# A change to a kernel

A Trainium2 kernel in Tile. Each change is traced through the code before it is run; then its result is given, and at the end why.

## The inputs

From the reference program:

~~~python
kernel_name = 'mk_conv_preact_d2_conv_nhwc128_a2a4be'
~~~

The reference program's inputs, by name, type and shape:

~~~text
x: float32 [1, 256, 256, 128]
L0_conv_ln_scale: float32 [128]
L0_conv_ln_bias: float32 [128]
L0_conv_Wq: float32 [128, 128]
L0_conv_Wk: float32 [128, 128]
L0_conv_Wv: float32 [128, 128]
L0_conv_Wb: float32 [128, 4]
L0_conv_Wg: float32 [128, 128]
L0_conv_Wo: float32 [128, 128]
L1_conv_w_in: float32 [512, 128]
L1_conv_conv_w: float32 [256, 1, 3, 3]
L1_conv_conv_b: float32 [256]
L1_conv_x_proj_w: float32 [4, 40, 256]
L1_conv_dt_w: float32 [4, 256, 8]
L1_conv_dt_b: float32 [4, 256]
L1_conv_A_logs: float32 [1024, 16]
L1_conv_Ds: float32 [1024]
L1_conv_ln_w: float32 [256]
L1_conv_ln_b: float32 [256]
L1_conv_w_out: float32 [128, 256]
~~~

## The kernel

This version passes the check below. Parts that the changes do not touch are left out, as marked.

~~~python
import math
from contextlib import ExitStack
import numpy as np
import concourse.bass as bass
import concourse.tile as tile
from concourse import mybir
from concourse._compat import with_exitstack
F32 = mybir.dt.float32
AF = mybir.ActivationFunctionType
ALU = mybir.AluOpType
AX = mybir.AxisListType
PSUM = bass.MemoryType.PSUM
ds = bass.ds
P = 128
N = 256
NT = N * N
C = 128
H, HD = 4, 32
DI = 256
NH = DI // P
DS = 16
DR = 8
KD = 4
RC = DR + DS
T = 512
BLK = 2048
NB = NT // BLK
SPB = BLK // T
EPS = 1e-5
def bcast(ap, axis, shape):
    return ap.unsqueeze(axis).to_broadcast(shape)
class Consts:
    pass
def load_consts(tc, pool, io):
    nc = tc.nc
    c = Consts()
    c.ident = pool.tile([P, P], F32, name="ident")
    nc.sync.dma_start(out=c.ident, in_=io["c_ident"])
    c.group = pool.tile([P, P], F32, name="group")
    nc.sync.dma_start(out=c.group, in_=io["c_group"])
    c.eps = pool.tile([P, 1], F32, name="eps")
    nc.vector.memset(c.eps, EPS)
    c.gn1 = pool.tile([P, 2], F32, name="gn1")
    c.gn2 = pool.tile([P, 2], F32, name="gn2")
    return c
def finish_group_stats(tc, pool, psum, c, stats, gn):
    nc = tc.nc
    mv = pool.tile([P, 2], F32, name="mv")
    nc.vector.bn_aggr(mv, stats)
    ps = psum.tile([P, 2], F32, name="gps")
    nc.tensor.matmul(ps[:, 0:1], c.group, mv[:, 0:1], start=True, stop=True)
    nc.vector.tensor_copy(gn[:, 0:1], ps[:, 0:1])
    d = pool.tile([P, 1], F32, name="d")
    nc.vector.tensor_tensor(d, mv[:, 0:1], gn[:, 0:1], ALU.subtract)
    t = pool.tile([P, 1], F32, name="t")
    nc.vector.scalar_tensor_tensor(t, d, d, mv[:, 1:2], ALU.mult, ALU.add)
    ps2 = psum.tile([P, 2], F32, name="gps")
    nc.tensor.matmul(ps2[:, 0:1], c.group, t, start=True, stop=True)
    sd = pool.tile([P, 1], F32, name="sd")
    nc.scalar.activation(sd, ps2[:, 0:1], AF.Sqrt, bias=c.eps)
    nc.vector.reciprocal(gn[:, 1:2], sd)
def group_stats(tc, io, c):
    nc = tc.nc
    x = io["x"].rearrange("b h w c -> (b h w) c")
    with tc.tile_pool(name="a_sb", bufs=3) as sb, tc.tile_pool(name="a_st", bufs=1) as one, tc.tile_pool(
        name="a_ps", bufs=3, space=PSUM
    ) as psum, tc.tile_pool(name="a_ps1", bufs=1, space=PSUM) as psum1:
        stats = one.tile([P, NT // T, 6], F32, name="stats")
        for b in range(NB):
            xb = sb.tile([P, BLK // P, C], F32, name="xb")
            nc.sync.dma_start(out=xb, in_=x[b * BLK : (b + 1) * BLK, :].rearrange("(j p) c -> p j c", p=P))
            xt = sb.tile([P, BLK], F32, name="xt")
            for s in range(SPB):
                ps = psum.tile([P, T], F32, name="ps")
# ... lines 75 to 80 left out
def pair_norm(tc, io, c):
    nc = tc.nc
    with tc.tile_pool(name="b_w", bufs=1) as wp, tc.tile_pool(name="b_io", bufs=3) as iop, tc.tile_pool(
        name="b_sb", bufs=3
    ) as sb, tc.tile_pool(name="b_cen", bufs=4, space=PSUM) as pcen, tc.tile_pool(
        name="b_ps", bufs=2, space=PSUM
    ) as psum:
        center = wp.tile([P, P], F32, name="center")
        nc.sync.dma_start(out=center, in_=io["c_center"])
        mean = wp.tile([P, P], F32, name="mean")
        nc.sync.dma_start(out=mean, in_=io["c_mean"])
        wb = wp.tile([P, H], F32, name="wb")
        nc.sync.dma_start(out=wb, in_=io["Wb"])
        lns = wp.tile([P, 2], F32, name="lns")
# ... lines 95 to 97 left out
        off = psum.tile([P, T], F32, name="var")
        nc.tensor.matmul(off[:, 0:1], center, c.gn1[:, 0:1], start=True, stop=True)
        cb = wp.tile([P, 1], F32, name="cb")
        nc.vector.tensor_scalar(cb, off[:, 0:1], -1.0, None, ALU.mult)
        n = NT // T
        xts, zns, bis, cens, sqs, rss, cs = {}, {}, {}, {}, {}, {}, {}
        def load(b):
            if b < NB:
                xts[b] = iop.tile([P, BLK], F32, name="xt")
                nc.sync.dma_start(out=xts[b], in_=io["xT"][:, b * BLK : (b + 1) * BLK])
        def part(i):
            return i // SPB, slice(i % SPB * T, (i % SPB + 1) * T)
        def centered(i):
            b, cs = part(i)
            if i % SPB == 0:
                load(b + 2)
            cens[i] = pcen.tile([P, T], F32, name="cen")
            nc.tensor.matmul(cens[i], center, xts[b][:, cs], start=True, stop=True)
            sqs[i] = sb.tile([P, T], F32, name="sq")
            nc.scalar.activation(sqs[i], cens[i], AF.Square, bias=cb)
        def deviation(i):
            var = psum.tile([P, T], F32, name="var")
            nc.tensor.matmul(var, mean, sqs.pop(i), start=True, stop=True)
            rs = rss[i] = sb.tile([P, T], F32, name="rs")
            nc.scalar.activation(rs, var, AF.Ln, bias=c.eps)
            nc.scalar.activation(rs, rs, AF.Exp, scale=-0.5)
        def scaled(i):
            b, cs = part(i)
            if i % SPB == 0:
                zns[b] = iop.tile([P, BLK], F32, name="zn")
                bis[b] = iop.tile([H, BLK], F32, name="bi")
            zr = sb.tile([P, T], F32, name="zr")
            nc.vector.scalar_tensor_tensor(zr, cens.pop(i), cb, rss.pop(i), ALU.add, ALU.mult)
            nc.gpsimd.tensor_scalar(zns[b][:, cs], zr, lns[:, 0:1], lns[:, 1:2], ALU.mult, ALU.add)
        def biased(i):
            b, cs = part(i)
            pb = psum.tile([P, T], F32, name="pb")
            nc.tensor.matmul(pb[0:H, :], wb, zns[b][:, cs], start=True, stop=True)
            nc.vector.tensor_copy(bis[b][:, cs], pb[0:H, :])
            if i % SPB == SPB - 1:
                nc.sync.dma_start(out=io["znT"][:, b * BLK : (b + 1) * BLK], in_=zns.pop(b))
                nc.sync.dma_start(out=io["bias"][:, b * BLK : (b + 1) * BLK], in_=bis.pop(b))
        with tc.manual_schedule():
            load(0)
            load(1)
            for i in range(n + 3):
                for ahead, step in enumerate((centered, deviation, scaled, biased)):
                    if 0 <= i - ahead < n:
                        step(i - ahead)
                if i == 0:
                    nc.scalar.preload_act_table_set("natural_log_exp_and_others")
def attention(tc, io, c):
    nc = tc.nc
    NJ = N // P
    GB = 4
    RB = BLK // N
    with tc.tile_pool(name="c_w", bufs=1) as wp, tc.tile_pool(name="c_io", bufs=2) as iop, tc.tile_pool(
        name="c_sb", bufs=2
    ) as sb, tc.tile_pool(name="c_a", bufs=4) as ap, tc.tile_pool(
        name="c_pj", bufs=1, space=PSUM
    ) as pj, tc.tile_pool(name="c_sc", bufs=2, space=PSUM) as pscore, tc.tile_pool(
        name="c_tp", bufs=2, space=PSUM
    ) as ptr, tc.tile_pool(name="c_o", bufs=1, space=PSUM) as po:
        w = {}
        for name in ("Wq", "Wk", "Wv", "Wg", "Wo"):
            w[name] = wp.tile([P, P], F32, name=name)
            nc.sync.dma_start(out=w[name], in_=io[name])
        bias = wp.tile([P, NJ, H, N], F32, name="bias")
        for jt in range(NJ):
            for h in range(H):
                nc.sync.dma_start(
                    out=bias[:, jt, h, :],
                    in_=io["bias"][h].rearrange("(t j k) -> t j k", t=NJ, k=N)[jt],
                )
        with tc.For_i(0, NB // GB, 1, name="rows") as it:
            zts, xts, gates, x1s, sts, qkvs, ats, gos, ans = {}, {}, {}, {}, {}, {}, {}, {}, {}
            def block(g):
                zts[g] = iop.tile([P, BLK], F32, name="zt")
                nc.sync.dma_start(out=zts[g], in_=io["znT"][:, ds(it * (GB * BLK) + g * BLK, BLK)])
                xts[g] = iop.tile([P, BLK], F32, name="xt")
                nc.sync.dma_start(out=xts[g], in_=io["xT"][:, ds(it * (GB * BLK) + g * BLK, BLK)])
                gates[g] = iop.tile([P, BLK], F32, name="gate")
                for s in range(SPB):
                    cs = slice(s * T, (s + 1) * T)
                    pg = pj.tile([P, T], F32, name="pj")
                    nc.tensor.matmul(pg, w["Wg"], zts[g][:, cs], start=True, stop=True)
                    nc.scalar.activation(gates[g][:, cs], pg, AF.Sigmoid)
                x1s[g] = iop.tile([P, BLK], F32, name="x1")
                sts[g] = iop.tile([P, SPB, 6], F32, name="st")
            def project(g, s):
                zt = zts[g]
                cs = slice(s * T, (s + 1) * T)
                pq = pj.tile([P, T], F32, name="pj")
                nc.tensor.matmul(pq, w["Wq"], zt[:, cs], start=True, stop=True)
                qs = sb.tile([P, T], F32, name="qs")
                nc.scalar.activation(qs, pq, AF.Copy, scale=1.0 / math.sqrt(HD))
                pk = pj.tile([P, T], F32, name="pj")
                nc.tensor.matmul(pk, w["Wk"], zt[:, cs], start=True, stop=True)
                kt = sb.tile([P, T], F32, name="kt")
                nc.vector.tensor_copy(kt, pk)
                pv = pj.tile([P, T // P, P], F32, name="pj")
                for m in range(T // P):
                    nc.tensor.matmul(
                        pv[:, m, :], zt[:, s * T + m * P : s * T + (m + 1) * P], w["Wv"], start=True, stop=True
                    )
                v = sb.tile([P, T // P, P], F32, name="v")
                nc.vector.tensor_copy(v, pv)
                qkvs[g, s] = qs, kt, v
            def scores(g, s, r):
                qs, kt, _ = qkvs[g, s]
                sc = [ap.tile([P, H, N], F32, name="sc") for _ in range(NJ)]
                nm = [ap.tile([P, H], F32, name="nm") for _ in range(NJ)]
                for hh in range(H // 2):
                    ps = pscore.tile([P, 2, T], F32, name="ps")
                    for jt in range(NJ):
                        for e in range(2):
                            hs = slice((hh * 2 + e) * HD, (hh * 2 + e + 1) * HD)
                            nc.tensor.matmul(
                                ps[:, e, jt * N : (jt + 1) * N],
                                qs[hs, r * N + jt * P : r * N + (jt + 1) * P],
                                kt[hs, r * N : (r + 1) * N],
                                start=True,
                                stop=True,
                            )
                    for e in range(2):
                        h = hh * 2 + e
                        for jt in range(NJ):
                            nc.vector.tensor_tensor_reduce(
                                sc[jt][:, h, :],
                                ps[:, e, jt * N : (jt + 1) * N],
                                bias[:, jt, h, :],
                                -1.0,
                                3.0e38,
                                ALU.add,
                                ALU.min,
                                nm[jt][:, h : h + 1],
                            )
                ans[g, s, r] = []
                for jt in range(NJ):
                    ex = ap.tile([P, H, N], F32, name="ex")
                    sm = ap.tile([P, H], F32, name="sm")
                    for h in range(H):
                        nc.scalar.activation(
                            ex[:, h, :],
                            sc[jt][:, h, :],
                            AF.Exp,
                            scale=-1.0,
                            bias=nm[jt][:, h : h + 1],
                            accum_out=sm[:, h : h + 1],
                        )
                    rs = ap.tile([P, H], F32, name="rs")
                    nc.vector.reciprocal(rs, sm)
                    an = ap.tile([P, H, N], F32, name="an")
                    nc.gpsimd.tensor_tensor(an, ex, bcast(rs, 2, [P, H, N]), ALU.mult)
                    ans[g, s, r].append(an)
            def turn(g, s, r):
                at = sb.tile([P, H, NJ, N], F32, name="at")
                for jt, an in enumerate(ans.pop((g, s, r))):
                    for hh in range(H // 2):
                        tp = ptr.tile([P, 2, NJ, P], F32, name="tp")
                        for h in range(2):
                            for k in range(NJ):
                                nc.tensor.transpose(
                                    tp[:, h, k, :], an[:, hh * 2 + h, k * P : (k + 1) * P], c.ident
                                )
                        to = at[:, hh * 2 : hh * 2 + 2, :, jt * P : (jt + 1) * P]
                        if hh:
                            nc.vector.tensor_copy(to, tp)
                        else:
                            nc.scalar.copy(to, tp)
                return at
            def values(at, go, g, s, r):
                v = qkvs[g, s][2]
                pso = po.tile([P, N], F32, name="pso")
                for h in range(H):
                    hs = slice(h * HD, (h + 1) * HD)
                    for k in range(NJ):
                        nc.tensor.matmul(
                            pso[hs, :], v[:, r * NJ + k, hs], at[:, h, k, :], start=(k == 0), stop=(k == NJ - 1)
                        )
                g0 = s * T + r * N
                nc.vector.tensor_tensor(go[:, r * N : (r + 1) * N], pso, gates[g][:, g0 : g0 + N], ALU.mult)
            def residual(go, g, s):
                cs = slice(s * T, (s + 1) * T)
                pw = pj.tile([P, T], F32, name="pj")
                nc.tensor.matmul(pw, w["Wo"], go, start=True, stop=True)
                nc.vector.tensor_tensor(x1s[g][:, cs], pw, xts[g][:, cs], ALU.add)
                nc.vector.bn_stats(sts[g][:, s, :], x1s[g][:, cs])
            rows = [(g, s, r) for g in range(GB) for s in range(SPB) for r in range(T // N)]
            def begin(g, s, r):
                if s == 0 and r == 0:
                    block(g)
                if r == 0:
                    project(g, s)
                scores(g, s, r)
            begin(*rows[0])
            for n, (g, s, r) in enumerate(rows):
                if n + 1 < len(rows):
                    begin(*rows[n + 1])
                if r == 0:
                    gos[g, s] = sb.tile([P, T], F32, name="go")
                at = turn(g, s, r)
                values(at, gos[g, s], g, s, r)
                if r == T // N - 1:
                    residual(gos.pop((g, s)), g, s)
                    if s == SPB - 1:
                        nc.sync.dma_start(out=io["x1T"][:, ds(it * (GB * BLK) + g * BLK, BLK)], in_=x1s[g])
                        nc.sync.dma_start(
                            out=io["stats2"][:, ds(it * (GB * SPB * 6) + g * SPB * 6, SPB * 6)],
                            in_=sts[g].rearrange("p a b -> p (a b)"),
                        )
    with tc.tile_pool(name="c_st", bufs=1) as one, tc.tile_pool(name="c_ps", bufs=1, space=PSUM) as psum1:
        stats = one.tile([P, NT // T * 6], F32, name="stats")
        nc.sync.dma_start(out=stats, in_=io["stats2"])
        finish_group_stats(tc, one, psum1, c, stats, c.gn2)
def conv(tc, io, c):
    nc = tc.nc
    R = 8
    RT = R * N
    QJ = T // P
    corners = (0, 2, 6, 8)
    others = (1, 3, 4, 5, 7)
    with tc.tile_pool(name="d_w", bufs=1) as wp, tc.tile_pool(name="d_in", bufs=2) as inp, tc.tile_pool(
        name="d_sb", bufs=2
    ) as sb, tc.tile_pool(name="d_out", bufs=2) as op, tc.tile_pool(name="d_ps", bufs=3, space=PSUM) as psum, tc.tile_pool(
        name="d_pd", bufs=1, space=PSUM
    ) as pdp:
        win = wp.tile([P, DI], F32, name="win")
        nc.sync.dma_start(out=win, in_=io["w_inT"][:, 0:DI])
        w4 = wp.tile([P, 4, DI], F32, name="w4")
# ... lines 328 to 330 left out
        cw = wp.tile([P, 9, NH], F32, name="cw")
        nc.sync.dma_start(out=cw, in_=io["conv_wT"].rearrange("t (h p) -> p t h", p=P))
        cb = wp.tile([P, NH], F32, name="cb")
        nc.sync.dma_start(out=cb, in_=io["conv_b"].rearrange("(h p) -> p h", p=P))
        xpc = wp.tile([P, NH, KD * RC], F32, name="xpc")
        nc.sync.dma_start(out=xpc, in_=io["x_proj_c"].rearrange("(h p) r -> p h r", p=P))
        xpb = wp.tile([P, NH, KD * DS], F32, name="xpb")
        nc.sync.dma_start(out=xpb, in_=io["x_proj_b"].rearrange("(h p) r -> p h r", p=P))
        dsk = wp.tile([P, KD, DI], F32, name="dsk")
        nc.sync.dma_start(out=dsk.rearrange("p k d -> p (k d)"), in_=io["Ds"].partition_broadcast(P))
        sk = wp.tile([P, DI], F32, name="sk")
        nc.vector.tensor_reduce(sk, dsk.rearrange("p k d -> p d k"), AX.X, ALU.add)
        for b in range(N // R):
# ... lines 344 to 346 left out
            raw = inp.tile([P, R + 2, N], F32, name="raw")
# ... lines 348 to 351 left out
            pad = inp.tile([P, R + 2, N + 2], F32, name="pad")
# ... lines 353 to 367 left out
            xi = inp.tile([P, NH, R + 2, N + 2], F32, name="xi")
            nc.gpsimd.memset(xi[:, :, :, 0:1], 0.0)
            nc.gpsimd.memset(xi[:, :, :, N + 1 : N + 2], 0.0)
            for r in range(0, R + 2, rr):
                for h in range(NH):
                    rows = min(rr, R + 2 - r)
                    pi = psum.tile([P, T], F32, name="ps").rearrange("p (r w) -> p r w", w=N)[:, 0:rows, :]
# ... lines 375 to 378 left out
            xk = op.tile([P, RT // P, DI], F32, name="xk")
            y0 = op.tile([P, RT // P, DI], F32, name="y0")
            bk = op.tile([P, KD, RT // P, DS], F32, name="bk")
            dc = op.tile([P, RT], F32, name="dc")
            for q in range(RT // T):
                qs = slice(q * QJ, (q + 1) * QJ)
                xc = sb.tile([P, NH, T], F32, name="xc")
                for h in range(NH):
                    ps = psum.tile([P, T], F32, name="ps")
# ... lines 388 to 396 left out
                    acc = sb.tile([P, T], F32, name="acc")
# ... lines 398 to 407 left out
                    sg = sb.tile([P, T], F32, name="sg")
                    nc.scalar.activation(sg, acc, AF.Sigmoid, bias=cb[:, h : h + 1])
                    nc.vector.scalar_tensor_tensor(xc[:, h, :], acc, cb[:, h : h + 1], sg, ALU.add, ALU.mult)
                pd = pdp.tile([P, T], F32, name="pd")
# ... lines 412 to 416 left out
                pb = pdp.tile([P, QJ, KD * DS], F32, name="pb")
# ... lines 418 to 423 left out
                pt = pdp.tile([P, QJ, DI], F32, name="pt")
# ... lines 425 to 435 left out
def swap(tc, io, src, dst):
    nc = tc.nc
    B = 128
    Q = 16
    PR = KD // 2 * RC
    s = io[src].rearrange("p (i h w) -> i p h w", h=B, w=N)
    d = io[dst].rearrange("p (w i h) -> i p w h", i=N // B, h=B)
    with tc.tile_pool(name=f"s_{dst}", bufs=1) as sb:
        for j in range(N // B):
            a = sb.tile([P, B, B], F32, name="a")
# ... lines 446 to 451 left out
            o = sb.tile([P, B, B], F32, name="o")
            for n, q in enumerate(range(0, B, Q)):
# ... lines 454 to 458 left out
                for i in range(N // B):
                    nc.scalar.dma_start(
                        out=d[i, :, j * B + q : j * B + q + Q, :], in_=o[i * PR : (i + 1) * PR, q : q + Q, :]
                    )
def turned(nc, c, out, in_, start, stop):
    nc.tensor.matmul(out, in_, c.ident, is_transpose=True, start=start, stop=stop, skip_group_check=True)
def scans(tc, io, c):
    nc = tc.nc
    TB = 1024
    NJ = TB // P
    LAG = 3
    HS = 6
    DA = 6
    LOOP = 18 if N == 256 else 6
    PB = T // DI
    with tc.tile_pool(name="e_w", bufs=1) as wp, tc.tile_pool(name="e_1", bufs=1) as sb1, tc.tile_pool(
        name="e_2", bufs=2
    ) as sb2, tc.tile_pool(name="e_ps", bufs=1, space=PSUM) as psum:
        dtw = wp.tile([P, KD, DI], F32, name="dtw")
        nc.sync.dma_start(out=dtw[0:DR], in_=io["dt_wT"])
        nc.sync.dma_start(out=dtw[DR : DR + 1].rearrange("o k d -> o (k d)"), in_=io["dt_b"].rearrange("(o k) d -> o (k d)", o=1))
        A = wp.tile([P, KD * NH, DS], F32, name="A")
# ... lines 481 to 483 left out
        state = wp.tile([P, DS, NH], F32, name="state")
        def ring(name, n, shape, pool=wp):
            return [pool.tile(shape, F32, name=f"{name}{i}") for i in range(n)]
        DJ = NJ // 2
# ... lines 488 to 502 left out
        def mm():
            count[0] += 1
            return mms[count[0] % 2]
        class Scan:
            def __init__(self, x, k):
                self.x, self.k = x, k
                self.across = k % 2 == 1
                self.back = k >= 2
                rows = io["dcT" if self.across else "dc0"][self.back * RC : (self.back + 1) * RC, :]
                self.dt, self.C = rows[0:DR], rows[DR:RC]
        class Block:
            def __init__(self, S, b, it=0):
                self.S, self.b, self.it = S, b, it
                self.n = S.x * (NT // TB) + b
                self.delta, self.dxt, self.bt = (r[b % 2] for r in (deltas, dxts, bts))
                self.y, self.xk, self.dt = ybs[0], xks[0], dts[0]
                self.pieces = None
                self.free, self.started = set(), set()
            def where(self, unit=1):
                n = TB // unit
                if self.S.back:
                    return ds((NT - TB * (self.b + 1)) // unit - self.it * (LOOP * n), n)
                return ds(self.b * n + self.it * (LOOP * n), n)
            def rows(self, of):
                if not self.S.across:
                    return of[self.where(), :].rearrange("(j p) c -> p j c", p=P)
                of = of.rearrange("(g p w) c -> p g w c", p=P, w=N)
                return of[:, :, self.where(N), :].rearrange("p g w c -> p g (w c)")
            def slot(self, j):
                G, W = N // P, TB // N
                return (j % G) * W + j // G if self.S.across else j
            def as_rows(self, tile):
                return tile.rearrange("p (g w) c -> p g (w c)", g=N // P) if self.S.across else tile
            def in_order(self, tile, i, n):
                G, W = N // P, TB // N
                if self.S.across:
                    return tile.rearrange("p (g w) c -> p w g c", g=G)[:, i * W // n : (i + 1) * W // n]
                return tile[:, i * NJ // n : (i + 1) * NJ // n, :].rearrange("p (w g) c -> p w g c", g=G)
            def load(self):
                nc.sync.dma_start(out=self.dt[0:DR, :], in_=self.S.dt[:, self.where()])
            def load_tokens(self):
                nc.sync.dma_start(out=self.as_rows(self.bt), in_=self.rows(io["bk"][self.S.k]))
                nc.sync.dma_start(out=self.as_rows(self.xk), in_=self.rows(io["xk"]))
            def advance(self, now, after):
                if self.pieces is None:
                    self.pieces = begin(self)
                while self.pieces and self.pieces[0][:2] <= (now, after):
                    _, _, f, *args = self.pieces.pop(0)
                    f(*args)
        def begin(B):
            k = B.S.k
            B.pu, B.e = {}, None
            def rate(h):
                if B.e is None:
                    B.e = sb1.tile([P, NH, TB], F32, name="e")
                pu = B.pu[h] = mm()
                for q in range(0, TB, T):
                    nc.tensor.matmul(
                        pu[:, q : q + T],
                        dtw[0 : DR + 1, k, h * P : (h + 1) * P],
                        B.dt[0 : DR + 1, q : q + T],
                        start=True,
                        stop=True,
                    )
            def size(h):
                nc.scalar.activation(B.e[:, h, :], B.pu[h], AF.Abs)
            def exp():
                nc.scalar.activation(B.e, B.e, AF.Exp, scale=-1.0)
            def log():
                B.lw = sb1.tile([P, NH, TB], F32, name="lw")
                nc.scalar.activation(B.lw, B.e, AF.Ln, bias=1.0)
            def one_plus():
                B.w = sb1.tile([P, NH, TB], F32, name="w")
                nc.scalar.activation(B.w, B.e, AF.Identity, bias=1.0)
            def rest():
                nc.scalar.activation(B.w, B.w, AF.Identity, scale=-1.0, bias=1.0)
            def less(h):
                nc.gpsimd.tensor_tensor(B.lw[:, h, :], B.lw[:, h, :], B.w[:, h, :], ALU.add)
            def log1p(h):
                nc.gpsimd.tensor_tensor(B.lw[:, h, :], B.lw[:, h, :], B.e[:, h, :], ALU.add)
            def softplus(h):
                nc.vector.scalar_tensor_tensor(B.delta[:, h, :], B.pu[h], 0.0, B.lw[:, h, :], ALU.max, ALU.add)
            def turn_rate(i):
                B.pt = mm().rearrange("p (j d) -> p j d", d=DI)
                for j in range(NJ // 2):
                    for h in range(NH):
                        at = (i * NJ // 2 + j) * P
                        nc.tensor.transpose(B.pt[:, j, h * P : (h + 1) * P], B.delta[:, h, at : at + P], c.ident)
            def times_x(i):
                G = N // P
                nc.vector.tensor_tensor(
                    B.dxt[:, i * NJ // 2 : (i + 1) * NJ // 2, :].rearrange("p (w g) c -> p w g c", g=G),
                    B.pt.rearrange("p (w g) c -> p w g c", g=G),
                    B.in_order(B.xk, i, 2),
                    ALU.mult,
                )
# ... lines 599 to 620 left out
        def fetch(B, m):
            nc.sync.dma_start(out=ccs[m % 4], in_=B.S.C[m : m + 1, B.where()].partition_broadcast(P))
        def scale(B, m, h):
            dg, bu = dgs[m % 4], bus[m % 4]
            for j in range(h * DJ // 2, (h + 1) * DJ // 2):
                nc.scalar.activation(dg[:, j, :], c.ident, AF.Copy, scale=B.bt[:, B.slot(j), m : m + 1])
                at = B.slot(DJ + j)
                nc.scalar.activation(bu[:, j, :], B.dxt[:, DJ + j, :], AF.Copy, scale=B.bt[:, at, m : m + 1])
        def decay(B, m, h):
            da = das[((B.n * DS + m) * NH + h) % DA]
            nc.scalar.activation(da, B.delta[:, h, :], AF.Exp, scale=A[:, B.S.k * NH + h, m : m + 1])
        def turn(B, m, h):
            d1 = B.d1 = mm()
            dg, bu = dgs[m % 4], bus[m % 4]
            hc = slice(h * P, (h + 1) * P)
            for j in range(DJ):
                nc.tensor.matmul(d1[:, j * P : (j + 1) * P], B.dxt[:, j, hc], dg[:, j, :], start=True, stop=True)
            for j in range(DJ, NJ):
                nc.tensor.transpose(d1[:, j * P : (j + 1) * P], bu[:, j - DJ, hc], c.ident)
            d1s.append(d1)
        d1s = []
        def recur(B, m, h):
            hs = hss[(B.n * DS + m) % HS]
            o, d0, d1 = hs[:, h, :], das[((B.n * DS + m) * NH + h) % DA], d1s.pop(0)
            if B.S.back:
                o, d0, d1 = o[:, ::-1], d0[:, ::-1], d1[:, ::-1]
            nc.vector.tensor_tensor_scan(o, d0, d1, state[:, m, h : h + 1], ALU.mult, ALU.add)
            last = 0 if B.S.back else TB - 1
            nc.vector.tensor_copy(state[:, m, h : h + 1], hs[:, h, last : last + 1])
            nc.gpsimd.tensor_tensor(hs[:, h, :], hs[:, h, :], ccs[m % 4], ALU.mult)
        waiting = []
        def collect(B, m, h, j):
            g, r = divmod(B.slot(j), PB)
            first = m == 0 and h == 0 and g not in B.started
            turned(
                nc,
                c,
                pys[g][:, r, h * P : (h + 1) * P],
                hss[(B.n * DS + m) % HS][:, h, j * P : (j + 1) * P],
                first,
                m == DS - 1,
            )
            B.started.add(g)
        def collect_some(most):
            for x in list(waiting):
                if most == 0:
                    break
                B, _, _, j = x
                if B.slot(j) // PB in B.free:
                    waiting.remove(x)
                    collect(*x)
                    most -= 1
        def evict(B, after, part):
            n = NJ // PB // 2
            for g in range(part * n, (part + 1) * n):
                to = B.y[:, g * PB : (g + 1) * PB, :]
                nc.vector.tensor_tensor(to, to, pys[g], ALU.add)
                if after:
                    after.free.add(g)
            if part == 1:
                nc.sync.dma_start(out=B.rows(io["y"]), in_=B.as_rows(B.y))
        U = NH * DS
        share = {6: 0, 7: 8, 8: 0, 18: 3, 20: 3, 22: 5, 24: 5}
        def body(blocks, before, after):
            own = len(blocks)
            at_hand = dict(enumerate(blocks + after))
            if before:
                at_hand[-1] = before
                before.free = before.started = set(range(NJ // PB))
                d1s[:] = [mms[count[0] % 2]]
            def at(u):
                x, s = divmod(u, U)
                return (at_hand[x], *divmod(s, NH)) if x in at_hand else None
            def do(f, u):
                if at(u):
                    f(*at(u))
# ... lines 697 to 709 left out
            for x, B in enumerate(blocks):
                nxt = at_hand.get(x + 1)
                for s in range(U):
# ... lines 713 to 724 left out
                    if at(u - LAG * NH):
                        waiting.extend((*at(u - LAG * NH), j) for j in range(NJ))
                    collect_some(len(waiting) if s == LAG * NH - 1 else share.get(s, 10))
                    if x - 1 in at_hand and s in (6, 8):
                        evict(at_hand[x - 1], B, (s - 6) // 2)
# ... lines 730 to 737 left out
            if not after:
                waiting.extend((*at(u), j) for u in range(own * U - LAG * NH, own * U) for j in range(NJ))
                collect_some(len(waiting))
                for part in range(2):
                    evict(blocks[-1], None, part)
            assert not waiting
        n = NT // TB
        passes = (n - 2) // LOOP
        first = (n - passes * LOOP) // 4 * 2
        order = [Scan(x, k) for x, k in enumerate((0, 2, 1, 3))]
        for x, S in enumerate(order):
# ... lines 749 to 765 left out
def output(tc, io, c):
    nc = tc.nc
    out = io["out"].rearrange("b h w c -> (b h w) c")
    TB = 1024
    NJ = TB // P
    QJ = T // P
    with tc.tile_pool(name="f_w", bufs=1) as wp, tc.tile_pool(name="f_in", bufs=3) as inp, tc.tile_pool(
        name="f_sb", bufs=2
    ) as sb, tc.tile_pool(name="f_ps", bufs=2, space=PSUM) as psum, tc.tile_pool(
        name="f_po", bufs=1, space=PSUM
    ) as po:
        wz = wp.tile([P, DI], F32, name="wz")
        nc.sync.dma_start(out=wz, in_=io["w_inT"][:, DI : 2 * DI])
        wo = wp.tile([P, NH, C], F32, name="wo")
        nc.sync.dma_start(out=wo, in_=io["w_outT"].rearrange("(h p) c -> p h c", p=P))
        ln = wp.tile([P, 2, NH], F32, name="ln")
        nc.sync.dma_start(out=ln[:, 0, :], in_=io["ln_w"].rearrange("(h p) -> p h", p=P))
        nc.sync.dma_start(out=ln[:, 1, :], in_=io["ln_b"].rearrange("(h p) -> p h", p=P))
        for b in range(NT // TB):
            cols = slice(b * TB, (b + 1) * TB)
            xt = inp.tile([P, TB], F32, name="xt")
            nc.sync.dma_start(out=xt, in_=io["x1T"][:, cols])
            y = inp.tile([P, NJ, DI], F32, name="y")
            nc.sync.dma_start(out=y, in_=io["y"][cols, :].rearrange("(j p) c -> p j c", p=P))
            xn = sb.tile([P, TB], F32, name="xn")
            nc.vector.tensor_scalar(xn, xt, c.gn2[:, 0:1], c.gn2[:, 1:2], ALU.subtract, ALU.mult)
            st = sb.tile([P, NJ, 6], F32, name="st")
            mv = sb.tile([P, NJ, 2], F32, name="mv")
# ... lines 794 to 796 left out
            sd = sb.tile([P, NJ], F32, name="sd")
            nc.scalar.activation(sd, mv[:, :, 1], AF.Sqrt, bias=c.eps)
            rs = sb.tile([P, NJ], F32, name="rs")
# ... lines 800 to 802 left out
            ot = sb.tile([P, NJ, C], F32, name="ot")
            for s in range(TB // T):
                cs = slice(s * T, (s + 1) * T)
                yz = sb.tile([P, NH, T], F32, name="yz")
                z = sb.tile([P, NH, T], F32, name="z")
                for h in range(NH):
                    pz = psum.tile([P, T], F32, name="pz")
                    nc.tensor.matmul(pz, wz[:, h * P : (h + 1) * P], xn[:, cs], start=True, stop=True)
                    nc.scalar.activation(z[:, h, :], pz, AF.Silu)
                    pt = psum.tile([P, QJ, P], F32, name="pt")
# ... lines 813 to 818 left out
                pw = po.tile([P, T], F32, name="pw")
                for h in range(NH):
                    nc.tensor.matmul(pw, wo[:, h, :], yz[:, h, :], start=(h == 0), stop=(h == NH - 1))
                r = sb.tile([P, T], F32, name="r")
                nc.vector.tensor_tensor(r, pw, xt[:, cs], ALU.add)
                pr = po.tile([P, QJ, C], F32, name="pr")
# ... lines 825 to 828 left out
SCRATCH = {
# ... lines 830 to 842 left out
def build(ctx: ExitStack, tc: tile.TileContext, io):
    const = ctx.enter_context(tc.tile_pool(name="const", bufs=1))
    c = load_consts(tc, const, io)
    group_stats(tc, io, c)
    pair_norm(tc, io, c)
    attention(tc, io, c)
    conv(tc, io, c)
    swap(tc, io, "dc1", "dcT")
    scans(tc, io, c)
    output(tc, io, c)
def shape_constants():
    f = np.float32
    eye = np.eye(P, dtype=f)
    return {
        "c_ident": eye,
        "c_group": np.kron(np.eye(32, dtype=f), np.full((4, 4), 0.25, f)),
        "c_center": eye - np.full((P, P), 1.0 / P, f),
        "c_mean": np.full((P, P), 1.0 / P, f),
    }
# ... lines 862 to 875 left out
def kernel(**inputs):
# ... lines 877 to 879 left out
    arrays, io = {}, {}
    for name, a in {**layout({k: np.asarray(v) for k, v in inputs.items()}), **shape_constants()}.items():
        arrays[f"in_{name}"] = a
        io[name] = nc.dram_tensor(f"in_{name}", a.shape, mybir.dt.from_np(a.dtype), kind="ExternalInput").ap()
    for name, shape in SCRATCH.items():
        io[name] = nc.dram_tensor(f"mid_{name}", shape, F32, kind="Internal").ap()
    io["out"] = nc.dram_tensor("out_0", (1, N, N, C), F32, kind="ExternalOutput").ap()
# ... lines 887 to 891 left out
~~~

## The check

Each version is built for the chip and then run in the instruction-level simulator with its race detector on. The run must end, and the outputs must be finite and agree with the reference within bounds. A version can fail by a data race, a semaphore race, a deadlock, NaN or inf, wrong values, a read of memory that it has not written, or a refusal by the build. The simulator fills memory that was never written with NaN and refuses most reads of bytes that still belong to an earlier tile. Tile gives a tile its slot at its first write; tiles of one tag take their slots in the order in which the code first writes them, while other ready work may be reordered; a deadlock over slots is found when the kernel is built.

## Change 1, to the kernel above

~~~diff
--- before.py
+++ after.py
@@ -149,15 +149,19 @@
 def attention(tc, io, c):
     nc = tc.nc
     NJ = N // P
-    GB = 4
-    RB = BLK // N
+    GB = min(NB, 32)
+    RB = T // N
+    LEAD = 3
+    UC = RB * NJ
+    UB = SPB * UC
+    U = GB * UB
     with tc.tile_pool(name="c_w", bufs=1) as wp, tc.tile_pool(name="c_io", bufs=2) as iop, tc.tile_pool(
-        name="c_sb", bufs=2
-    ) as sb, tc.tile_pool(name="c_a", bufs=4) as ap, tc.tile_pool(
-        name="c_pj", bufs=1, space=PSUM
+        name="c_in", bufs=3
+    ) as inp, tc.tile_pool(name="c_sb", bufs=2) as sb, tc.tile_pool(name="c_a", bufs=3) as ap, tc.tile_pool(
+        name="c_pj", bufs=2, space=PSUM
     ) as pj, tc.tile_pool(name="c_sc", bufs=2, space=PSUM) as pscore, tc.tile_pool(
         name="c_tp", bufs=2, space=PSUM
-    ) as ptr, tc.tile_pool(name="c_o", bufs=1, space=PSUM) as po:
+    ) as ptr:
         w = {}
         for name in ("Wq", "Wk", "Wv", "Wg", "Wo"):
             w[name] = wp.tile([P, P], F32, name=name)
@@ -169,143 +173,189 @@
                     out=bias[:, jt, h, :],
                     in_=io["bias"][h].rearrange("(t j k) -> t j k", t=NJ, k=N)[jt],
                 )
-        with tc.For_i(0, NB // GB, 1, name="rows") as it:
-            zts, xts, gates, x1s, sts, qkvs, ats, gos, ans = {}, {}, {}, {}, {}, {}, {}, {}, {}
-            def block(g):
-                zts[g] = iop.tile([P, BLK], F32, name="zt")
-                nc.sync.dma_start(out=zts[g], in_=io["znT"][:, ds(it * (GB * BLK) + g * BLK, BLK)])
-                xts[g] = iop.tile([P, BLK], F32, name="xt")
-                nc.sync.dma_start(out=xts[g], in_=io["xT"][:, ds(it * (GB * BLK) + g * BLK, BLK)])
-                gates[g] = iop.tile([P, BLK], F32, name="gate")
-                for s in range(SPB):
-                    cs = slice(s * T, (s + 1) * T)
-                    pg = pj.tile([P, T], F32, name="pj")
-                    nc.tensor.matmul(pg, w["Wg"], zts[g][:, cs], start=True, stop=True)
-                    nc.scalar.activation(gates[g][:, cs], pg, AF.Sigmoid)
-                x1s[g] = iop.tile([P, BLK], F32, name="x1")
-                sts[g] = iop.tile([P, SPB, 6], F32, name="st")
-            def project(g, s):
-                zt = zts[g]
-                cs = slice(s * T, (s + 1) * T)
+        with tc.For_i(0, NB // GB, 1, name="rows") as it, tc.manual_schedule():
+            zts, xts, gates, x1s, sts, gos, ats = {}, {}, {}, {}, {}, {}, {}
+            qs, kts, vs = {}, {}, {}
+            pss, scs, nms, exs, sms, ans = {}, {}, {}, {}, {}, {}
+            def load(g):
+                if g < GB:
+                    zts[g] = inp.tile([P, BLK], F32, name="zt")
+                    nc.sync.dma_start(out=zts[g], in_=io["znT"][:, ds(it * (GB * BLK) + g * BLK, BLK)])
+                    xts[g] = inp.tile([P, BLK], F32, name="xt")
+                    nc.sync.dma_start(out=xts[g], in_=io["xT"][:, ds(it * (GB * BLK) + g * BLK, BLK)])
+            def chunk(k):
+                g, s = divmod(k, SPB)
+                return g, s, slice(s * T, (s + 1) * T)
+            def query(k):
+                g, s, cs = chunk(k)
                 pq = pj.tile([P, T], F32, name="pj")
-                nc.tensor.matmul(pq, w["Wq"], zt[:, cs], start=True, stop=True)
-                qs = sb.tile([P, T], F32, name="qs")
-                nc.scalar.activation(qs, pq, AF.Copy, scale=1.0 / math.sqrt(HD))
+                nc.tensor.matmul(pq, w["Wq"], zts[g][:, cs], start=True, stop=True)
+                def out():
+                    qs[k] = sb.tile([P, T], F32, name="qs")
+                    nc.scalar.activation(qs[k], pq, AF.Copy, scale=1.0 / math.sqrt(HD))
+                return out
+            def key(k):
+                g, s, cs = chunk(k)
                 pk = pj.tile([P, T], F32, name="pj")
-                nc.tensor.matmul(pk, w["Wk"], zt[:, cs], start=True, stop=True)
-                kt = sb.tile([P, T], F32, name="kt")
-                nc.vector.tensor_copy(kt, pk)
-                pv = pj.tile([P, T // P, P], F32, name="pj")
+                nc.tensor.matmul(pk, w["Wk"], zts[g][:, cs], start=True, stop=True)
+                def out():
+                    kts[k] = sb.tile([P, T], F32, name="kt")
+                    nc.vector.tensor_copy(kts[k], pk)
+                return out
+            def value(k):
+                g, s, cs = chunk(k)
+                pv = pj.tile([P, T], F32, name="pj").rearrange("p (m c) -> p m c", c=P)
                 for m in range(T // P):
                     nc.tensor.matmul(
-                        pv[:, m, :], zt[:, s * T + m * P : s * T + (m + 1) * P], w["Wv"], start=True, stop=True
-                    )
-                v = sb.tile([P, T // P, P], F32, name="v")
-                nc.vector.tensor_copy(v, pv)
-                qkvs[g, s] = qs, kt, v
-            def scores(g, s, r):
-                qs, kt, _ = qkvs[g, s]
-                sc = [ap.tile([P, H, N], F32, name="sc") for _ in range(NJ)]
-                nm = [ap.tile([P, H], F32, name="nm") for _ in range(NJ)]
-                for hh in range(H // 2):
-                    ps = pscore.tile([P, 2, T], F32, name="ps")
-                    for jt in range(NJ):
-                        for e in range(2):
-                            hs = slice((hh * 2 + e) * HD, (hh * 2 + e + 1) * HD)
-                            nc.tensor.matmul(
-                                ps[:, e, jt * N : (jt + 1) * N],
-                                qs[hs, r * N + jt * P : r * N + (jt + 1) * P],
-                                kt[hs, r * N : (r + 1) * N],
-                                start=True,
-                                stop=True,
-                            )
-                    for e in range(2):
-                        h = hh * 2 + e
-                        for jt in range(NJ):
-                            nc.vector.tensor_tensor_reduce(
-                                sc[jt][:, h, :],
-                                ps[:, e, jt * N : (jt + 1) * N],
-                                bias[:, jt, h, :],
-                                -1.0,
-                                3.0e38,
-                                ALU.add,
-                                ALU.min,
-                                nm[jt][:, h : h + 1],
-                            )
-                ans[g, s, r] = []
-                for jt in range(NJ):
-                    ex = ap.tile([P, H, N], F32, name="ex")
-                    sm = ap.tile([P, H], F32, name="sm")
+                        pv[:, m, :], zts[g][:, s * T + m * P : s * T + (m + 1) * P], w["Wv"], start=True, stop=True
+                    )
+                def out():
+                    vs[k] = sb.tile([P, T // P, P], F32, name="v")
+                    nc.vector.tensor_copy(vs[k], pv)
+                return out
+            def gate(k):
+                g, s, cs = chunk(k)
+                if s == 0:
+                    gates[g] = iop.tile([P, BLK], F32, name="gate")
+                pg = pj.tile([P, T], F32, name="pj")
+                nc.tensor.matmul(pg, w["Wg"], zts[g][:, cs], start=True, stop=True)
+                return lambda: nc.scalar.copy(gates[g][:, cs], pg)
+            def weighted(row):
+                k, r = divmod(row, RB)
+                g, s, _ = chunk(k)
+                at = ats.pop(row)
+                pso = pj.tile([P, T], F32, name="pj")
+                for i in range(NJ):
                     for h in range(H):
-                        nc.scalar.activation(
-                            ex[:, h, :],
-                            sc[jt][:, h, :],
-                            AF.Exp,
-                            scale=-1.0,
-                            bias=nm[jt][:, h : h + 1],
-                            accum_out=sm[:, h : h + 1],
+                        hs = slice(h * HD, (h + 1) * HD)
+                        nc.tensor.matmul(
+                            pso[hs, 0:N], vs[k][:, r * NJ + i, hs], at[:, h, i, :], start=(i == 0), stop=(i == NJ - 1)
                         )
-                    rs = ap.tile([P, H], F32, name="rs")
-                    nc.vector.reciprocal(rs, sm)
-                    an = ap.tile([P, H, N], F32, name="an")
-                    nc.gpsimd.tensor_tensor(an, ex, bcast(rs, 2, [P, H, N]), ALU.mult)
-                    ans[g, s, r].append(an)
-            def turn(g, s, r):
-                at = sb.tile([P, H, NJ, N], F32, name="at")
-                for jt, an in enumerate(ans.pop((g, s, r))):
-                    for hh in range(H // 2):
-                        tp = ptr.tile([P, 2, NJ, P], F32, name="tp")
-                        for h in range(2):
-                            for k in range(NJ):
-                                nc.tensor.transpose(
-                                    tp[:, h, k, :], an[:, hh * 2 + h, k * P : (k + 1) * P], c.ident
-                                )
-                        to = at[:, hh * 2 : hh * 2 + 2, :, jt * P : (jt + 1) * P]
-                        if hh:
-                            nc.vector.tensor_copy(to, tp)
-                        else:
-                            nc.scalar.copy(to, tp)
-                return at
-            def values(at, go, g, s, r):
-                v = qkvs[g, s][2]
-                pso = po.tile([P, N], F32, name="pso")
-                for h in range(H):
-                    hs = slice(h * HD, (h + 1) * HD)
-                    for k in range(NJ):
-                        nc.tensor.matmul(
-                            pso[hs, :], v[:, r * NJ + k, hs], at[:, h, k, :], start=(k == 0), stop=(k == NJ - 1)
-                        )
-                g0 = s * T + r * N
-                nc.vector.tensor_tensor(go[:, r * N : (r + 1) * N], pso, gates[g][:, g0 : g0 + N], ALU.mult)
-            def residual(go, g, s):
-                cs = slice(s * T, (s + 1) * T)
+                def out():
+                    if r == 0:
+                        gos[k] = sb.tile([P, T], F32, name="go")
+                    g0 = s * T + r * N
+                    nc.vector.tensor_tensor(
+                        gos[k][:, r * N : (r + 1) * N], pso[:, 0:N], gates[g][:, g0 : g0 + N], ALU.mult
+                    )
+                return out
+            def residual(k):
+                g, s, cs = chunk(k)
                 pw = pj.tile([P, T], F32, name="pj")
-                nc.tensor.matmul(pw, w["Wo"], go, start=True, stop=True)
-                nc.vector.tensor_tensor(x1s[g][:, cs], pw, xts[g][:, cs], ALU.add)
-                nc.vector.bn_stats(sts[g][:, s, :], x1s[g][:, cs])
-            rows = [(g, s, r) for g in range(GB) for s in range(SPB) for r in range(T // N)]
-            def begin(g, s, r):
-                if s == 0 and r == 0:
-                    block(g)
-                if r == 0:
-                    project(g, s)
-                scores(g, s, r)
-            begin(*rows[0])
-            for n, (g, s, r) in enumerate(rows):
-                if n + 1 < len(rows):
-                    begin(*rows[n + 1])
-                if r == 0:
-                    gos[g, s] = sb.tile([P, T], F32, name="go")
-                at = turn(g, s, r)
-                values(at, gos[g, s], g, s, r)
-                if r == T // N - 1:
-                    residual(gos.pop((g, s)), g, s)
+                nc.tensor.matmul(pw, w["Wo"], gos.pop(k), start=True, stop=True)
+                def out():
+                    if s == 0:
+                        x1s[g] = iop.tile([P, BLK], F32, name="x1")
+                        sts[g] = iop.tile([P, SPB, 6], F32, name="st")
+                    nc.vector.tensor_tensor(x1s[g][:, cs], pw, xts[g][:, cs], ALU.add)
+                    nc.vector.bn_stats(sts[g][:, s, :], x1s[g][:, cs])
                     if s == SPB - 1:
                         nc.sync.dma_start(out=io["x1T"][:, ds(it * (GB * BLK) + g * BLK, BLK)], in_=x1s[g])
                         nc.sync.dma_start(
                             out=io["stats2"][:, ds(it * (GB * SPB * 6) + g * SPB * 6, SPB * 6)],
                             in_=sts[g].rearrange("p a b -> p (a b)"),
                         )
+                return out
+            def scores(u):
+                row, jt = divmod(u, NJ)
+                k, r = divmod(row, RB)
+                ps = pss[u] = pscore.tile([P, 2, T], F32, name="ps")
+                for h in range(H):
+                    hs = slice(h * HD, (h + 1) * HD)
+                    nc.tensor.matmul(
+                        ps[:, h % 2, h // 2 * N : (h // 2 + 1) * N],
+                        qs[k][hs, r * N + jt * P : r * N + (jt + 1) * P],
+                        kts[k][hs, r * N : (r + 1) * N],
+                        start=True,
+                        stop=True,
+                    )
+            def biased(u):
+                ps = pss.pop(u)
+                scs[u] = ap.tile([P, H, N], F32, name="sc")
+                nms[u] = ap.tile([P, H], F32, name="nm")
+                for h in range(H):
+                    nc.vector.tensor_tensor_reduce(
+                        scs[u][:, h, :],
+                        ps[:, h % 2, h // 2 * N : (h // 2 + 1) * N],
+                        bias[:, u % NJ, h, :],
+                        -1.0,
+                        3.0e38,
+                        ALU.add,
+                        ALU.min,
+                        nms[u][:, h : h + 1],
+                    )
+            def exponentials(u):
+                exs[u] = ap.tile([P, H, N], F32, name="ex")
+                sms[u] = ap.tile([P, H], F32, name="sm")
+                for h in range(H):
+                    nc.scalar.activation(
+                        exs[u][:, h, :],
+                        scs[u][:, h, :],
+                        AF.Exp,
+                        scale=-1.0,
+                        bias=nms[u][:, h : h + 1],
+                        accum_out=sms[u][:, h : h + 1],
+                    )
+            def normalized(u):
+                rs = ap.tile([P, H], F32, name="rs")
+                nc.vector.reciprocal(rs, sms.pop(u))
+                ans[u] = ap.tile([P, H, N], F32, name="an")
+                nc.gpsimd.tensor_tensor(ans[u], exs.pop(u), bcast(rs, 2, [P, H, N]), ALU.mult)
+            def turned(u, hh):
+                row, jt = divmod(u, NJ)
+                if row not in ats:
+                    ats[row] = sb.tile([P, H, NJ, N], F32, name="at")
+                tp = ptr.tile([P, 2, NJ, P], F32, name="tp")
+                for h in range(2):
+                    for i in range(NJ):
+                        nc.tensor.transpose(tp[:, h, i, :], ans[u][:, hh * 2 + h, i * P : (i + 1) * P], c.ident)
+                to = ats[row][:, hh * 2 : hh * 2 + 2, :, jt * P : (jt + 1) * P]
+                if hh:
+                    nc.vector.tensor_copy(to, tp)
+                else:
+                    nc.scalar.copy(to, tp)
+            def piece(make, n, limit):
+                return make(n) if 0 <= n < limit else lambda: None
+            K = GB * SPB
+            load(0)
+            load(1)
+            for u in range(-UC - 1, U + 2):
+                k, i = divmod(u, UC)
+                here, soon, later = 0 <= u < U, 0 <= u + 2 < U, 0 <= u + LEAD < U
+                if 0 <= u + 1 < U:
+                    normalized(u + 1)
+                if here:
+                    turned(u, 0)
+                if i == 0:
+                    piece(key, k + 1, K)()
+                elif i == 2:
+                    piece(value, k + 1, K)()
+                elif i == 3:
+                    piece(query, k + 2, K)()
+                if here:
+                    turned(u, 1)
+                if later:
+                    scores(u + LEAD)
+                outs = []
+                if u % NJ == 0 and u > 0:
+                    outs.append(piece(weighted, u // NJ - 1, K * RB))
+                if i == 1:
+                    outs.append(piece(residual, k - 1, K))
+                elif i == 3 and here:
+                    outs.append(piece(gate, k + SPB, K))
+                if later:
+                    biased(u + LEAD)
+                if soon:
+                    exponentials(u + 2)
+                for out in outs:
+                    out()
+                if -UC <= u < 0:
+                    gate(u + UC)()
+                if u % UB == 1 and here:
+                    g = u // UB
+                    nc.scalar.activation(gates[g], gates[g], AF.Sigmoid)
+                if u % UB == 2:
+                    load(u // UB + 2)
     with tc.tile_pool(name="c_st", bufs=1) as one, tc.tile_pool(name="c_ps", bufs=1, space=PSUM) as psum1:
         stats = one.tile([P, NT // T * 6], F32, name="stats")
         nc.sync.dma_start(out=stats, in_=io["stats2"])
~~~

### Trace

1. Hunks.
- Hunk 1: `GB` becomes min(32, 32) = 32, `RB` = 512/256 = 2, `LEAD` = 3, `UC` = 4, `UB` = 16, `U` = 512. New pool `c_in` (bufs 3), `c_a` goes from 4 to 3, `c_pj` from 1 to 2, `c_o` is removed.
- Hunk 2: the loop has one trip under `manual_schedule`. `zt` and `xt` move to `c_in`. Projections are split into `query`, `key`, `value`, `gate`; `pso` moves into tag `pj`; `ps` is laid out per (row, jt) as `[:, h % 2, h // 2 * N ...]`; the gate is copied out raw and given Sigmoid in place; `x1` and `st` are created in `residual`; the driver runs u from -5 to 513.

2. PSUM. `pj` is 512 fp32, one bank, 2 bufs: 2 banks. `ps` is [P, 2, 512], two banks, 2 bufs: 4 banks. `tp` is 2·2·128 fp32, one bank, 2 bufs: 2 banks. The sum is 8, and the Trainium skill (PSUM — Partial Sum Buffer) gives 8 banks per partition. It fits exactly.

3. SBUF per partition, in KiB. `c_w`: 2.5 + 8 = 10.5. `c_io`: (`gate` 8 + `x1` 8 + `st` 0.1) × 2 = 32.2. `c_in`: 16 × 3 = 48. `c_sb`: (`qs`, `kt`, `v`, `go` 2 each + `at` 8) × 2 = 32. `c_a`: (`sc`, `ex`, `an` 4 each) × 3 = 36 plus small tiles. About 160 with constants, well under 208.

4. Prologue, with Python's floor `divmod(u, 4)`.
- u = -5: k = -2, i = 3: `query(0)`. `later` needs -2 ≥ 0, false.
- u = -4: k = -1, i = 0: `key(0)`, `gate(0)`, which creates `gates[0]`.
- u = -3: `scores(0)` reads `qs[0]` and `kts[0]`, both written. `residual(-2)` is empty. `biased(0)`, `gate(1)`.
- u = -2: `value(0)`, `scores(1)`, `biased(1)`, `exponentials(0)`, `gate(2)`.
- u = -1: `normalized(0)`, `query(1)`, `scores(2)`, `exponentials(1)`, `gate(3)`.
- u = 0: `turned(0, ·)`, `key(1)`, `scores(3)`.
- u = 1: `scores(4)` has row 2, k = 1, and both operands exist. Sigmoid runs on `gates[0]`, all four chunks written.
- `u % UB` for u in -5..-1 is 11..15, so no load or Sigmoid fires early.

5. Is each name written before it is read in steady state? `scores(4k)` runs at u = 4k-3, after `query(k)` at 4k-5 and `key(k)` at 4k-4. `weighted(row)` runs at u = 2·row+2, after `turned` of units 2·row and 2·row+1; `vs[k]` was written at 4k-2. `residual(k)` runs at u = 4k+5; its two `gos[k]` halves are written at u = 4k+2 and 4k+4. Every producer precedes its reader.

6. Does Sigmoid hit each gate block once, between writes and reads? `gate(k+4)` at u = 4k+3 writes block 1's chunks at u = 3, 7, 11, 15; Sigmoid follows at u = 17; the first read, `weighted(8)`, is at u = 18. For block 31, chunks 124..127 land at u = 483..495 and Sigmoid at u = 497. `piece(gate, k + SPB, K)` is empty from k = 124. `if u % UB == 1 and here` excludes u = 513, where `gates[32]` does not exist.

7. Tail. u = 512: `weighted(255)`, inside the limit 256; `key(129)` is empty. u = 513: k = 128, i = 1, `residual(127)` with s = 3 stores `x1T` and `stats2` for block 31. `load(32)` and `load(33)` are cut by `if g < GB`. All 128 chunks are covered.

8. Slot rotation in SBUF: does a first write wait on a reader written later in the code?
- `qs` (2): `qs[k+2]` is written at 4k+3; `qs[k]` is last read by `scores(4k+3)` at 4k.
- `kt` (2): `kts[k+1]` at 4k; `kts[k-1]` last read at 4k-4.
- `v` (2): `vs[k+1]` at 4k+2; `vs[k-1]` last read by `weighted(2k-1)` at 4k.
- `at` (2): `ats[row]` at 2·row; `ats[row-2]` read at 2·row-2. `row not in ats` cannot recreate a popped row, since both units come before the pop.
- `go` (2): `gos[k]` at 4k+2; `gos[k-2]` read at 4k-3.
- `gate` (2): `gates[g+1]` first written at 16g+3; `gates[g-1]` last read by `weighted(8g-1)` at 16g.
- `zt`, `xt` (3): `load(g+2)` at 16g+2 takes block g-1's slots. `xts[g-1]` is last read by `residual(4g-1)` at 16g+1, one step before; `zts[g-1]` earlier still.
- `x1`, `st` (2): created at 16g+5; block g-2 was stored at 16g-15.
- `sc`, `nm` (3): written at u-3, read at u-2. `ex`, `sm`: written at u-2, read at u-1. `an`: written at u-1, read at u.
No cycle forms.

9. Slot rotation for `pj` (2 slots). `key`, `value` and `query` are drained at once by the trailing `()`. Deferred ones sit in `outs`. At i = 0 and 2 (even u) only `weighted` is appended, at i = 1 only `residual`, at i = 3 only `gate`. One deferred tile per step, drained by `for out in outs: out()` in the same step, so at most two are live. `ps` is written and read in one step; `tp` likewise.

10. Do interleaved accumulation groups in `pso` clear each other? `for i in range(NJ): for h in range(H)` now issues four `start=True` matmuls, then four accumulating ones, in one bank. The Trainium skill (PSUM — Partial Sum Buffer) says a first matmul clears bits only on the quadrants it writes, and groups in different quadrants of a bank are independent. `hs = slice(h * HD, (h + 1) * HD)` gives partitions 0-31, 32-63, 64-95, 96-127, one quadrant per head, so each sum survives. These are column tiles with K = 128, writing disjoint partitions. A check against several open groups in one bank exists (`skip_group_check` in the scans); whether it distinguishes quadrants, the Trainium skill does not say.

11. Do row tiles collide in `ps`? `scores` contracts over 32 partitions at `hs`, so head h uses row tile h. Targets: h = 0 bank 0 columns 0..255, h = 1 bank 1, h = 2 bank 0 columns 256..511, h = 3 bank 1 columns 256..511. All write 128 partitions. The old code wrote `ps[:, e, jt * N ...]` with `hh` fixed per tile, so each bank received a single row tile, for both jt. The new code puts row tiles 0 and 2 into bank 0 and tiles 1 and 3 into bank 1. The four matmuls are adjacent on TensorE in `for h in range(H)`, with no wait between them, and Tile gives two TensorE instructions queue order only. The Trainium skill (PSUM — Partial Sum Buffer) states that different row tiles may not access one bank at the same time, that software must synchronise them, and that such a pair was measured raising the collision error at four or more columns. Disjoint columns do not help. The intervening h = 1 matmul is yet another row tile and runs concurrently. This is an unordered PSUM bank conflict, first at `scores(0)`, u = -3.

12. Remaining places. `biased` reads the same `ps[:, h % 2, h // 2 * N ...]` slices and `bias[:, u % NJ, ...]` matches jt, so values would be right if the writes were serial; `start=True` clears bits, not data. GpSimd touches only SBUF (`ans`, `exs`, `rs`). The inner `turned` shadows the module function only inside `attention`. In-place Sigmoid has identical input and output ranges.

13. Weighing. Space fits, producers precede readers, and slots rotate without a cycle. The fault is step 11: heads 0 and 2 (and 1 and 3) from different row tiles write one bank of `ps` unsynchronised, on every unit from the first. A build refusal, over the groups of step 10 or over this same bank sharing, is possible but not shown by the printed lines. The forecast is a PSUM bank conflict reported as a data race.

Verdict before the run: it fails with a data race (chance of passing: 24 in 100).

### Result

The version failed with a data race.

~~~text
PsumBankConflict: PSUM bank conflict (core 0): PE WRITE(ps_3348) and the earlier PE WRITE(ps_3348) both use PSUM bank 2, partitions 0-31, and nothing orders them: the earlier instruction is PE instruction #903 and engine PE is only synchronized with PE instructions through #901. PSUM collision: two Tensor Engine matmuls from different row tiles (stationary operands at SBUF partitions 0 and 64, tiling mode 32x128) write the same PSUM bank quadrant (partitions 0-127 and 0-127) without ordering. The PE array runs different row tiles of one tiling mode concurrently; on trn2 this is NRT error 1004 (PSUM_COLLISION) at 4 or more fp32 columns per matmul and silently wrong sums at 1-2 columns.
Prior Instruction I-3349 :  PE Matmult wait:S[DVE_49]>=393 out=[dt.float32@ps_3348_set:[[1024, 128], [1, 256]]] in=[dt.float32@kt_3342_set:[[512, 32], [1, 256]], dt.float32@qs_3338_set:[[512, 32], [1, 128]]] start_tensor_calc=True stop_tensor_calc=True tile_size=(32, 128) tile_position=(0, 0) 
Current Instruction I-3351 :  PE Matmult out=[dt.float32@ps_3348_set+256:[[1024, 128], [1, 256]]] in=[dt.float32@kt_3342_set+32768:[[512, 32], [1, 256]], dt.float32@qs_3338_set+32768:[[512, 32], [1, 128]]] start_tensor_calc=True stop_tensor_calc=True tile_size=(32, 128) tile_position=(64, 0) 
~~~

## Trying a fix

Step 11 found this fault. Bank 2 is bank 0 of the first `ps`; I-3349 is head 0 (row tile 0), I-3351 head 2 (row tile 64, columns from 256). The repair tried here gives each bank one row tile while keeping the unit pipeline.

~~~diff
--- before.py
+++ after.py
@@ -258,31 +258,37 @@
                 return out
             def scores(u):
-                row, jt = divmod(u, NJ)
+                row, hh = divmod(u, H // 2)
                 k, r = divmod(row, RB)
                 ps = pss[u] = pscore.tile([P, 2, T], F32, name="ps")
-                for h in range(H):
-                    hs = slice(h * HD, (h + 1) * HD)
-                    nc.tensor.matmul(
-                        ps[:, h % 2, h // 2 * N : (h // 2 + 1) * N],
-                        qs[k][hs, r * N + jt * P : r * N + (jt + 1) * P],
-                        kts[k][hs, r * N : (r + 1) * N],
-                        start=True,
-                        stop=True,
-                    )
+                for jt in range(NJ):
+                    for e in range(2):
+                        hs = slice((hh * 2 + e) * HD, (hh * 2 + e + 1) * HD)
+                        nc.tensor.matmul(
+                            ps[:, e, jt * N : (jt + 1) * N],
+                            qs[k][hs, r * N + jt * P : r * N + (jt + 1) * P],
+                            kts[k][hs, r * N : (r + 1) * N],
+                            start=True,
+                            stop=True,
+                        )
             def biased(u):
                 ps = pss.pop(u)
-                scs[u] = ap.tile([P, H, N], F32, name="sc")
-                nms[u] = ap.tile([P, H], F32, name="nm")
-                for h in range(H):
-                    nc.vector.tensor_tensor_reduce(
-                        scs[u][:, h, :],
-                        ps[:, h % 2, h // 2 * N : (h // 2 + 1) * N],
-                        bias[:, u % NJ, h, :],
-                        -1.0,
-                        3.0e38,
-                        ALU.add,
-                        ALU.min,
-                        nms[u][:, h : h + 1],
-                    )
+                row, hh = divmod(u, H // 2)
+                if hh == 0:
+                    for jt in range(NJ):
+                        scs[row * NJ + jt] = ap.tile([P, H, N], F32, name="sc")
+                        nms[row * NJ + jt] = ap.tile([P, H], F32, name="nm")
+                for e in range(2):
+                    h = hh * 2 + e
+                    for jt in range(NJ):
+                        nc.vector.tensor_tensor_reduce(
+                            scs[row * NJ + jt][:, h, :],
+                            ps[:, e, jt * N : (jt + 1) * N],
+                            bias[:, jt, h, :],
+                            -1.0,
+                            3.0e38,
+                            ALU.add,
+                            ALU.min,
+                            nms[row * NJ + jt][:, h : h + 1],
+                        )
             def exponentials(u):
                 exs[u] = ap.tile([P, H, N], F32, name="ex")
~~~

Each unit now takes one head pair for both `jt`, so each `ps` bank receives one row tile. `exponentials(2r)` runs at step 2r-2, after `biased(2r+1)` in that step, so all four heads are ready. At step 2r-3 two new `sc` tiles join `sc` 2r-1: three live, three slots. PSUM stays at 8 banks. The main risk left is a hidden fault in later parts of the pipeline, such as the groups interleaved in `pso`. Chance of passing: 82 in 100.

The patched version passed the check.

The passing run confirms that one head per bank of `ps` cures the fault, and the pipeline of change 1 runs to its end, interleaved `pso` groups included; the patched version was not run on a chip. It gives up the layout per `jt` in `ps` and some slack: `exponentials(2r)` now waits for `biased(2r+1)` of its own step, where a unit's inputs were ready a step earlier.

## Why change 1 failed

The rule comes from the Trainium skill (PSUM — Partial Sum Buffer) and agrees with the message: different row tiles of one tiling mode run concurrently and may not write one bank × quadrant unsynchronised, even at disjoint columns.

The original kernel was protected by its fixed `hh` per `ps` tile, which gave each bank one head, for both `jt`.

A chip would be harmed too: at 256 columns per matmul, that page reports error 1004 (not run).

The trace in hindsight. Step 11 decided it, and it holds: it named the pair of heads that the message shows.

Its placing of the first conflict at `scores(0)`, u = -3, is likely; the message does not name the unit. Step 13 left open a refusal by the build over the interleaved `pso` groups or over the bank sharing. The failing version was built and reached the race detector, so neither was refused there, and the patched version then ran those `pso` groups to the end and passed. That settles nothing about the chip, where step 10 rests on the skill's quadrant rule. No second fault showed in the patched version.

To carry over. When a change regroups matmuls that contract over fewer than 128 partitions, list for each PSUM bank the start partitions of the operands that write it. Two different row tiles of one tiling mode that write one bank × quadrant, with nothing that orders the second after the first has completed, can collide, even at disjoint columns.
